# A change to a kernel

A Trainium2 kernel in raw Bass. Each change is traced through the code before it is run; then its result is given, and at the end why.

## The inputs

From the reference program:

~~~python
kernel_name = 'mk_hybrid_d1_jaxref_r4_18c4ee'
~~~

The reference program's inputs, by name, type and shape:

~~~text
L0_attn_a_x: float32 [16, 512, 256]
L0_attn_a_Wq: float32 [256, 256]
L0_attn_a_Wk: float32 [256, 256]
L0_attn_a_Wv: float32 [256, 256]
L0_attn_a_Wo: float32 [256, 256]
L0_attn_b_Wq: float32 [256, 256]
L0_attn_b_bq: float32 [256]
L0_attn_b_Wk: float32 [256, 256]
L0_attn_b_bk: float32 [256]
L0_attn_b_Wv: float32 [256, 256]
L0_attn_b_bv: float32 [256]
L0_attn_b_Wf: float32 [16, 256]
L0_attn_b_bf: float32 [16]
L0_attn_b_Wo: float32 [256, 256]
L0_attn_b_bo: float32 [256]
L0_ffn_router_w: float32 [64, 256]
L0_ffn_w_gate: float32 [64, 256, 192]
L0_ffn_w_up: float32 [64, 256, 192]
L0_ffn_w_down: float32 [64, 192, 256]
L0_ffn_ws_gate_up: float32 [256, 384]
L0_ffn_ws_down: float32 [192, 256]
~~~

## The kernel

This version passes the check below. Parts that the changes do not touch are left out, as marked.

~~~python
import numpy as np
def wait(eng, sem, value):
    if not isinstance(value, int) or value > 0:
        eng.wait_ge(sem, value)
def passed_by(eng, passed):
    eng.sem_inc(passed, 1)
def walk(eng, total, trip, look_back, stages):
    deepest = max(lag for lag, _ in stages)
    lead = trip * -(-(deepest + look_back) // trip)
    def step(s, k, peeled):
        for lag, stage in stages:
            if not peeled or 0 <= s - lag < total:
                stage(s - lag, (k - lag) % trip)
    for s in range(lead):
        step(s, s % trip, True)
    with eng.Fori(lead // trip, total // trip) as i:
        for k in range(trip):
            step(i * trip + k, k, False)
    for s in range(total, total + deepest):
        step(s, s % trip, True)
def turns(n, k, trip):
    return n // trip if isinstance(n, int) else (n - k) // trip
def attention_project(nc, dram, x_in, wq, wk, wv, const, ahead):
    import concourse.bass as bass
    from concourse import mybir
    from contextlib import ExitStack
    fp32, bf16 = mybir.dt.float32, mybir.dt.bfloat16
    ALU, ACT = mybir.AluOpType, mybir.ActivationFunctionType
    P, D, H, DK = 128, 256, 16, 16
    TPB, TRIP = 4, 8
    S = TPB * P
    SEQS = 16
    TILES = SEQS * TPB
    HALF = DK // 2
    with ExitStack() as ctx:
        def sb(name, shape, dt=fp32):
            return ctx.enter_context(nc.sbuf_tensor("a1_" + name, shape, dt))
        def pb(name, shape, dt=fp32):
            return ctx.enter_context(nc.psum_tensor("a1_" + name, shape, dt))
        def sem(name):
            return nc.alloc_semaphore("a1_" + name)
        w_rows = sb("w_rows", [P, 6, D])
        w_qk = sb("w_qk", [P, 2, 2 * D])
        w_v = sb("w_v", [P, 2, D])
        ident = const["ident_sb"]
        cos = sb("cos", [P, TPB, DK])
        sin = sb("sin", [P, TPB, DK])
        minus_half = sb("minus_half", [P, 1])
        eps = sb("eps", [P, 1])
        xt = sb("xt", [P, TRIP, D])
        stats = sb("stats", [P, 2, 6])
        mean_var = sb("mean_var", [P, TPB, 2])
        var_eps = sb("var_eps", [P, 2, 1])
        rstd = sb("rstd", [P, TPB, 1])
        xn = sb("xn", [P, TPB, D])
        xnT = sb("xnT", [P, 2, 2, P])
        rot_cos = sb("rot_cos", [P, 2, 2 * D])
        rot_sin = sb("rot_sin", [P, 2, 2 * D])
        qk = sb("qk", [P, 2, 2 * D])
        v = sb("v", [P, 2, TPB, D])
        rest = sb("rest", [P, 2, 2 * D])
        parts = sb("parts", [P, 2, 3, 4, S], bf16)
        ps_x = pb("ps_x", [P, 2, P])
        ps_qk = [pb(f"ps_qk{u}", [P, 2 * D]) for u in range(2)]
        ps_v = [pb(f"ps_v{u}", [P, D]) for u in range(2)]
        ps_t = [pb(f"ps_t{u}", [P, 4, P]) for u in range(2)]
        const_in, w_turned, w_copied, setup = sem("const_in"), sem("w_turned"), sem("w_copied"), sem("setup")
        x_loaded = [sem(f"x_loaded{k}") for k in range(TRIP)]
        stats_done, mv_done, ve_done, rstd_done, xn_done = (sem(n) for n in ("stats_done", "mv_done", "ve_done", "rstd_done", "xn_done"))
        x_turned, xnT_done, qk_projected, v_projected, v_copied = (sem(n) for n in ("x_turned", "xnT_done", "qk_projected", "v_projected", "v_copied"))
        rot_done, qk_done, qk_turned, high_done, rest_done, mid_done, low_done = (sem(n) for n in (
            "rot_done", "qk_done", "qk_turned", "high_done", "rest_done", "mid_done", "low_done"))
        v_stored = [sem(f"v_stored{u}") for u in range(2)]
        parts_stored = [sem(f"parts_stored{u}") for u in range(2)]
        dve_passed, ahead_loaded = sem("dve_passed"), sem("ahead_loaded")
        block = ctx.enter_context(nc.Block())
        @block.sync
        def _(sp):
            for i, w in enumerate((wq, wk, wv)):
                sp.dma_start(w_rows[:, 2 * i:2 * i + 2, :], w.rearrange("(c p) d -> p c d", p=P)).then_inc(const_in, 16)
            sp.dma_start(ident[:], const["ident"]).then_inc(const_in, 16)
            sp.dma_start(cos[:], const["cos"]).then_inc(const_in, 16)
            sp.dma_start(sin[:], const["sin"]).then_inc(const_in, 16)
            def load(n, k):
                j, u = k % TPB, k % 2
                wait(sp, xn_done, n - TRIP + 1)
                sp.dma_start(xt[:, k, :], x_in[bass.ds(n * P, P), :]).then_inc(x_loaded[k], 16)
            def store_v(n, k):
                if k % TPB == TPB - 1:
                    sp.wait_ge(v_copied, n + 1)
                    first = (n - TPB + 1) * P
                    sp.dma_start(dram["v"][bass.ds(first, S), :].rearrange("(t p) d -> p t d", p=P), v[:, k // TPB]).then_inc(v_stored[k // TPB], 16)
            def store_parts(n, k):
                if k % TPB == TPB - 1:
                    sp.wait_ge(high_done, n + 1)
                    sp.wait_ge(mid_done, n + 1)
                    sp.wait_ge(low_done, n + 1)
                    sp.dma_start(dram["parts"][turns(n, k % TPB, TPB)].rearrange("g p t -> p g t"),
                                 parts[:, k // TPB].rearrange("p k g t -> p (k g) t")).then_inc(parts_stored[k // TPB], 16)
            walk(sp, TILES, TRIP, TRIP, [(0, load), (11, store_v), (14, store_parts)])
            for s in range(2):
                sp.wait_ge(v_stored[s], 16 * SEQS // 2)
                sp.wait_ge(parts_stored[s], 16 * SEQS // 2)
        @block.gpsimd
        def _(pool):
            nc.gpsimd.memset(minus_half[:], -0.5).then_inc(setup, 1)
            nc.gpsimd.memset(eps[:], 1e-5).then_inc(setup, 1)
            pool.wait_ge(setup, 2)
            def inverse_deviation(n, k):
                j, u = k % TPB, k % 2
                pool.wait_ge(mv_done, n + 1)
                nc.gpsimd.tensor_tensor(var_eps[:, u], mean_var[:, j, 1:2], eps[:], ALU.add).then_inc(ve_done, 1)
                pool.wait_ge(ve_done, n + 1)
                nc.gpsimd.tensor_tensor(rstd[:, j], var_eps[:, u], minus_half[:], ALU.pow).then_inc(rstd_done, 1)
            def split(n, k):
                j, u = k % TPB, k % 2
                pool.wait_ge(mid_done, n + 1)
                nc.gpsimd.tensor_tensor(parts[:, k // TPB, 2, :, j * P:(j + 1) * P], rest[:, u, :].rearrange("p (g t) -> p g t", g=4), parts[:, k // TPB, 1, :, j * P:(j + 1) * P],
                                        ALU.subtract).then_inc(low_done, 1)
            def rotated(n, k):
                j, u = k % TPB, k % 2
                pool.wait_ge(rot_done, n + 1)
                wait(pool, qk_turned, n - 1)
                nc.gpsimd.tensor_tensor(qk[:, u, :], rot_cos[:, u, :], rot_sin[:, u, :], ALU.add).then_inc(qk_done, 1)
            walk(pool, TILES, TRIP, TRIP, [(0, inverse_deviation), (4, rotated), (7, split)])
        @block.vector
        def _(dve):
            for i in range(6):
                dve.wait_ge(w_turned, i + 1)
                for c in range(2):
                    dst = w_qk[:, c, i * P:(i + 1) * P] if i < 4 else w_v[:, c, (i - 4) * P:(i - 3) * P]
                    last = nc.vector.tensor_copy(dst, ps_t[i % 2][:, c, :])
                last.then_inc(w_copied, 1)
            def statistics(n, k):
                j, u = k % TPB, k % 2
                dve.wait_ge(x_loaded[k], 16 * (turns(n, k, TRIP) + 1))
                nc.vector.bn_stats(stats[:, u, :], xt[:, k, :]).then_inc(stats_done, 1)
                dve.wait_ge(stats_done, n + 1)
                wait(dve, xn_done, n - 3)
                passed_by(dve, dve_passed)
                nc.vector.bn_aggr(mean_var[:, j, :], stats[:, u, :]).then_inc(mv_done, 1)
            def normalise(n, k):
                j, u = k % TPB, k % 2
                dve.wait_ge(rstd_done, n + 1)
                wait(dve, x_turned, n - 3)
                nc.vector.tensor_scalar(xn[:, j, :], xt[:, k, :], mean_var[:, j, 0:1], rstd[:, j],
                                        ALU.subtract, ALU.mult).then_inc(xn_done, 1)
            def rotate(n, k):
                j, u = k % TPB, k % 2
                if j == 0 and isinstance(n, int) and n == 0:
                    dve.wait_ge(const_in, 16 * 6)
                dve.wait_ge(qk_projected, n + 1)
                wait(dve, qk_done, n - 1)
                heads = ps_qk[u][:].rearrange("p (h d) -> p h d", d=DK)
                turned = rot_sin[:, u, :].rearrange("p (h d) -> p h d", d=DK)
                cos_b = cos[:, j, :].rearrange("p (o d) -> p o d", o=1).to_broadcast([P, 2 * H, DK])
                nc.vector.tensor_tensor(rot_cos[:, u, :].rearrange("p (h d) -> p h d", d=DK), heads, cos_b, ALU.mult)
                for part in range(2):
                    dims = slice(part * HALF, (part + 1) * HALF)
                    sin_b = sin[:, j, dims].rearrange("p (o d) -> p o d", o=1).to_broadcast([P, 2 * H, HALF])
                    last = nc.vector.tensor_tensor(turned[:, :, dims], heads[:, :, 1 - part::2], sin_b, ALU.mult)
                last.then_inc(rot_done, 1)
            def remainder(n, k):
                j, u = k % TPB, k % 2
                dve.wait_ge(high_done, n + 1)
                wait(dve, low_done, n - 1)
                nc.vector.tensor_tensor(rest[:, u, :].rearrange("p (g t) -> p g t", g=4), ps_t[u][:], parts[:, k // TPB, 0, :, j * P:(j + 1) * P],
                                        ALU.subtract).then_inc(rest_done, 1)
            walk(dve, TILES, TRIP, TRIP, [(0, statistics), (4, rotate), (6, remainder), (1, normalise)])
        @block.scalar
        def _(act):
            for held, source in ahead:
                act.dma_start(held, source).then_inc(ahead_loaded, 16)
            def evacuate_x(n, k):
                j, u = k % TPB, k % 2
                act.wait_ge(x_turned, n + 1)
                wait(act, v_projected, n - 1)
                nc.scalar.activation(xnT[:, u], ps_x[:], ACT.Copy).then_inc(xnT_done, 1)
            def evacuate_v(n, k):
                j, u = k % TPB, k % 2
                act.wait_ge(v_projected, n + 1)
                if j == 0:
                    wait(act, v_stored[k // TPB], 16 * turns(n, k, TRIP))
                nc.scalar.activation(v[:, k // TPB, j, :], ps_v[u][:], ACT.Copy).then_inc(v_copied, 1)
            def high(n, k):
                j, u = k % TPB, k % 2
                act.wait_ge(qk_turned, n + 1)
                if j == 0:
                    wait(act, parts_stored[k // TPB], 16 * turns(n, k, TRIP))
                nc.scalar.activation(parts[:, k // TPB, 0, :, j * P:(j + 1) * P], ps_t[u][:], ACT.Copy).then_inc(high_done, 1)
            def middle(n, k):
                j, u = k % TPB, k % 2
                act.wait_ge(rest_done, n + 1)
                nc.scalar.activation(parts[:, k // TPB, 1, :, j * P:(j + 1) * P], rest[:, u, :].rearrange("p (g t) -> p g t", g=4), ACT.Copy).then_inc(mid_done, 1)
            walk(act, TILES, TRIP, TRIP, [(7, middle), (2, evacuate_x), (3, evacuate_v), (5, high)])
            act.wait_ge(ahead_loaded, 16 * len(ahead))
        @block.tensor
        def _(pe):
            pe.wait_ge(const_in, 16 * 6)
            for i in range(6):
                wait(pe, w_copied, i - 1)
                for c in range(2):
                    last = nc.tensor.transpose(ps_t[i % 2][:, c, :], w_rows[:, i, c * P:(c + 1) * P], ident[:])
                last.then_inc(w_turned, 1)
            pe.wait_ge(w_copied, 6)
            def turn_x(n, k):
                j, u = k % TPB, k % 2
                pe.wait_ge(xn_done, n + 1)
                wait(pe, xnT_done, n)
                for c in range(2):
                    last = nc.tensor.transpose(ps_x[:, c, :], xn[:, j, c * P:(c + 1) * P], ident[:])
                last.then_inc(x_turned, 1)
            def project(n, k):
                j, u = k % TPB, k % 2
                pe.wait_ge(xnT_done, n + 1)
                wait(pe, rot_done, n - 1)
                for c in range(2):
                    last = nc.tensor.matmul(ps_qk[u][:], xnT[:, u, c, :], w_qk[:, c, :], start=c == 0, stop=c == 1)
                last.then_inc(qk_projected, 1)
                wait(pe, v_copied, n - 1)
                for c in range(2):
                    last = nc.tensor.matmul(ps_v[u][:], xnT[:, u, c, :], w_v[:, c, :], start=c == 0, stop=c == 1)
                last.then_inc(v_projected, 1)
            def turn_qk(n, k):
                j, u = k % TPB, k % 2
                pe.wait_ge(qk_done, n + 1)
                wait(pe, rest_done, n - 1)
                for g in range(4):
                    last = nc.tensor.transpose(ps_t[u][:, g, :], qk[:, u, g * P:(g + 1) * P], ident[:])
                last.then_inc(qk_turned, 1)
            walk(pe, TILES, TRIP, TRIP, [(2, turn_x), (3, project), (5, turn_qk)])
def attention_mix(nc, dram, x_in, x_out, const):
    import concourse.bass as bass
    from concourse import mybir
    from contextlib import ExitStack
    fp32, bf16 = mybir.dt.float32, mybir.dt.bfloat16
    ALU, ACT, AX = mybir.AluOpType, mybir.ActivationFunctionType, mybir.AxisListType
    P, D, H, DK, S = 128, 256, 16, 16, 512
    SEQS, QT = 16, S // P
    PERIOD = 2 * H
    Q_PARTS = (0, 0, 1, 1, 0, 2)
    K_PARTS = (0, 1, 0, 1, 2, 0)
    SLOTS = len(Q_PARTS)
    K_MAX = SLOTS * DK
    K_ALL = K_MAX + 2
    HALF = H // 2
    VW = 2 * DK
    L_TURN, L_MSPLIT, L_S, L_PV, L_OCOPY, L_OTURN, L_ONORM = 1, 2, 12, 17, 18, 19, 20
    L_ATT = L_ONORM + 1
    with ExitStack() as ctx:
        def sb(name, shape, dt=fp32):
            return ctx.enter_context(nc.sbuf_tensor("a2_" + name, shape, dt))
        def pb(name, shape, dt=fp32):
            return ctx.enter_context(nc.psum_tensor("a2_" + name, shape, dt))
        def sem(name):
            return nc.alloc_semaphore("a2_" + name)
        woT = sb("woT", [P, 2, D])
        ident, wo_rows = const["ident_sb"], const["wo_rows"]
        qs = [sb(f"qs{u}", [P, H, S], bf16) for u in range(2)]
        ks = [sb(f"ks{u}", [P, H, S], bf16) for u in range(2)]
        vs = sb("vs", [P, QT, D])
        va = [sb(f"va{u}", [P, QT, H * VW]) for u in range(2)]
        xr = [sb(f"xr{u}", [P, QT, D]) for u in range(2)]
        row_max = sb("row_max", [P, 2, QT, H])
        m_parts = sb("m_parts", [HALF, 2, 2, S], bf16)
        probs = sb("probs", [P, 2, 4, QT, S])
        o_sb = sb("o_sb", [P, 2, S])
        rden = sb("rden", [P, 2, QT, 4])
        att = sb("att", [P, 2, QT, D])
        attT = sb("attT", [P, 2, 4, P])
        xo = sb("xo", [P, 2, 2, D])
        ps_m = [pb(f"ps_m{u}", [P, S]) for u in range(2)]
        ps_s = [pb(f"ps_s{u}", [P, 2, S]) for u in range(2)]
# ... lines 274 to 356 left out
        def _(pool):
# ... lines 358 to 379 left out
            walk(pool, SEQS, 2, 2, [(0, spread), (2, store)])
# ... lines 381 to 476 left out
        def _(dve):
# ... lines 478 to 488 left out
            def low_max(n, step):
# ... lines 490 to 493 left out
                nc.vector.scalar_tensor_tensor(m_parts[:, f, 1, :], ps_w[0:HALF].rearrange("p a b -> p (a b)"), -1.0, m_parts[:, f, 0, :],
                                               ALU.mult, ALU.subtract).then_inc(m_low, 1)
            def normalise(n, step):
                if n.h % 4 != 3:
                    return
                group = n.k // 4
                dve.wait_ge(o_turned, n.count(PERIOD // 4, group + 1))
                heads = ps_w[:].rearrange("p t (j w) -> p t j w", w=VW)
                nc.vector.reciprocal(rden[:, group % 2], heads[:, :, :, DK]).then_inc(rden_done, 1)
                dve.wait_ge(rden_done, n.count(PERIOD // 4, group + 1))
                h0 = n.h - 3
                dst = att[:, n.u, :, h0 * DK:(h0 + 4) * DK].rearrange("p t (j d) -> p t j d", d=DK)
                over = rden[:, group % 2].rearrange("p t (j o) -> p t j o", o=1).to_broadcast([P, QT, 4, DK])
                nc.vector.tensor_tensor(dst, heads[:, :, :, 0:DK], over, ALU.mult).then_inc(o_normed, 1)
# ... lines 508 to 518 left out
            walk_heads(dve, [(0, maxima(0)), (L_MSPLIT, low_max), (A_PROJ[0] - H + 2, residual(0)), (A_PROJ[1] - H + 2, residual(1)),
                       (L_ONORM, normalise), (0, maxima(1))])
        @block.scalar
        def _(act):
            def high_max(n, step):
# ... lines 524 to 528 left out
                nc.scalar.activation(m_parts[:, f, 0, :], ps_w[0:HALF].rearrange("p a b -> p (a b)"), ACT.Copy, scale=-1.0).then_inc(m_high, 1)
            def exponentials(n, step):
# ... lines 531 to 533 left out
                for half in range(2):
                    act.wait_ge(s_ready, n.count(2 * PERIOD, 2 * n.k + half + 1))
                    nc.scalar.activation(probs[:, group % 2, n.h % 4, 2 * half:2 * half + 2, :], ps_s[half][:], ACT.Exp,
                                         scale=DK ** -0.5).then_inc(exp_done, 1)
# ... lines 538 to 553 left out
def moe_route(nc, tag, dram, x_in, const):
# ... lines 555 to 559 left out
    P, D, T, E, B = 128, 256, 8192, 64, 4
    TILES = T // P
    order = const["order"]
    x_rows, x_turned_all = const["x_rows"], const["x_turned"]
    with ExitStack() as ctx:
        def sb(name, shape, dt=fp32):
            return ctx.enter_context(nc.sbuf_tensor(f"{tag}r_" + name, shape, dt))
        def pb(name, shape, dt=fp32):
            return ctx.enter_context(nc.psum_tensor(f"{tag}r_" + name, shape, dt))
        def sem(name):
            return nc.alloc_semaphore(f"{tag}r_" + name)
# ... lines 571 to 577 left out
        mean_var = sb("mean_var", [P, B, 2])
        var_eps = sb("var_eps", [P, B, 1])
        rstd = sb("rstd", [P, B, 1])
        xn = sb("xn", [P, B, D])
# ... lines 582 to 598 left out
        (stats_done, mv_done, ve_done, rstd_done, xn_done, x_turned, xnT_done, xnT_kept, logits_ready, top_done, logit_done, exp_done, top8_done,
         marked_done, value_done, picked_done, recip_done, gate_done, value_turned, order_done) = (sem(n) for n in (
             "stats_done", "mv_done", "ve_done", "rstd_done", "xn_done", "x_turned", "xnT_done", "xnT_kept", "logits_ready", "top_done", "logit_done",
# ... lines 602 to 605 left out
        def tile(n, k):
            return k % 2 * (TILES // 2) + turns(n, k % 2, 2)
# ... lines 608 to 610 left out
        def _(sp):
# ... lines 612 to 616 left out
            def store_rows(n, k):
                sp.wait_ge(xn_done, n + 1)
                sp.dma_start(rows(dram["rows"], n, k)[:, 0:D], xn[:, k, :]).then_inc(xn_stored[k], 16)
# ... lines 620 to 622 left out
            walk(sp, TILES, B, B, [(0, load), (8, store_rows), (16, store_gates)])
            sp.wait_ge(pad_stored, 16)
            for k in range(B):
                sp.wait_ge(xn_stored[k], 16 * TILES // B)
                sp.wait_ge(gate_stored[k], 16 * TILES // B)
        @block.gpsimd
        def _(pool):
# ... lines 630 to 633 left out
            def inverse_deviation(n, k):
                pool.wait_ge(mv_done, n + 1)
                nc.gpsimd.tensor_tensor(var_eps[:, k], mean_var[:, k, 1:2], eps[:], ALU.add).then_inc(ve_done, 1)
                pool.wait_ge(ve_done, n + 1)
                wait(pool, xn_done, n - B + 1)
                nc.gpsimd.tensor_tensor(rstd[:, k], var_eps[:, k], minus_half[:], ALU.pow).then_inc(rstd_done, 1)
            walk(pool, TILES, B, B, [(0, inverse_deviation)])
        @block.vector
        def _(dve):
            dve.wait_ge(w_turned, 1)
            nc.vector.tensor_copy(rwT[:], ps_x[0][:, :, 0:E]).then_inc(w_copied, 1)
            def statistics(n, k):
                dve.wait_ge(x_loaded[k], 16 * (turns(n, k, B) + 1))
                nc.vector.bn_stats(stats[:, k, :], x_rows[:, bass.ds(tile(n, k), 1), :]).then_inc(stats_done, 1)
            def aggregate(n, k):
                dve.wait_ge(stats_done, n + 1)
                passed_by(dve, dve_passed)
                nc.vector.bn_aggr(mean_var[:, k, :], stats[:, k, :]).then_inc(mv_done, 1)
            def normalise(n, k):
                dve.wait_ge(rstd_done, n + 1)
                wait(dve, x_turned, n - B + 1)
                wait(dve, xn_stored[k], 16 * turns(n, k, B))
                nc.vector.tensor_scalar(xn[:, k, :], x_rows[:, bass.ds(tile(n, k), 1), :], mean_var[:, k, 0:1], rstd[:, k],
                                        ALU.subtract, ALU.mult).then_inc(xn_done, 1)
# ... lines 658 to 660 left out
            def shift(n, k):
                dve.wait_ge(top_done, n + 1)
                wait(dve, exp_done, n - B + 1)
                nc.vector.tensor_scalar(logit[:, k, :], ps_l[k % 2][:], top_logit[:, k], -104.0, ALU.subtract, ALU.max).then_inc(logit_done, 1)
# ... lines 665 to 672 left out
            def values(n, k):
                dve.wait_ge(marked_done, n + 1)
                wait(dve, value_turned, n - B + 1)
                nc.vector.tensor_scalar(value[:, k, :], marked[:, k, :], MARK / 2, rank_value[:, bass.ds(n, 1)], ALU.is_lt, ALU.mult).then_inc(value_done, 1)
            def pick(n, k):
# ... lines 678 to 680 left out
                nc.vector.scalar_tensor_tensor(picked[:, k, :], marked[:, k, :], MARK / 2, expd[:, k, :], ALU.is_lt, ALU.mult,
# ... lines 682 to 685 left out
            walk(dve, TILES, B, B, [(0, statistics), (10, invert), (9, pick), (9, values), (8, mark), (7, eight_largest),
                                    (0, aggregate), (6, shift), (5, maximum), (1, normalise)])
        @block.scalar
        def _(act):
            def evacuate_x(n, k):
                act.wait_ge(x_turned, n + 1)
# ... lines 692 to 694 left out
            def gates(n, k):
                act.wait_ge(recip_done, n + 1)
                wait(act, gate_stored[k], 16 * turns(n, k, B))
                nc.scalar.activation(gate[:, k, :], picked[:, k, :], ACT.Copy, scale=total[:, k]).then_inc(gate_done, 1)
# ... lines 699 to 706 left out
            walk(act, TILES, B, B, [(3, evacuate_x), (7, exponential), (11, put_order), (11, gates)])
            act.wait_ge(order_done, TILES)
            act.wait_ge(xnT_kept, TILES)
        @block.tensor
        def _(pe):
# ... lines 712 to 715 left out
            def turn_x(n, k):
                pe.wait_ge(xn_done, n + 1)
                wait(pe, xnT_kept, n - 1)
                for c in range(2):
                    last = nc.tensor.transpose(ps_x[k % 2][:, c, :], xn[:, k, c * P:(c + 1) * P], ident[:])
                last.then_inc(x_turned, 1)
# ... lines 722 to 732 left out
            walk(pe, TILES, B, B, [(3, turn_x), (4, logits), (10, turn_values)])
def moe_shared(nc, tag, x_out, const):
# ... lines 735 to 739 left out
    P, D, T, E, SF, CAP = 128, 256, 8192, 64, 192, 128
    SR = SF - P
    S = 512
    ROUNDS, B = CAP // 8, 4
    assert T // S == ROUNDS
    order, slots, x_rows, x_turned = const["order"], const["slots"], const["x_rows"], const["x_turned"]
    with ExitStack() as ctx:
        def sb(name, shape, dt=fp32):
            return ctx.enter_context(nc.sbuf_tensor(f"{tag}s_" + name, shape, dt))
        def pb(name, shape, dt=fp32):
            return ctx.enter_context(nc.psum_tensor(f"{tag}s_" + name, shape, dt))
        def sem(name):
            return nc.alloc_semaphore(f"{tag}s_" + name)
# ... lines 753 to 780 left out
        def _(sp):
# ... lines 782 to 784 left out
            walk(sp, ROUNDS, B, B, [(0, store)])
# ... lines 786 to 788 left out
        def _(pe):
            def gate_up(r, k):
                wait(pe, silu_done, 2 * (r - 1))
                for i in range(3):
                    for c in range(2):
                        last = nc.tensor.matmul(ps_h[k % 2][i][:], w_gu[:, c, i, :], x_turned[:, c, bass.ds(r * S, S)], start=c == 0, stop=c == 1)
# ... lines 795 to 804 left out
            walk(pe, ROUNDS, B, B, [(0, gate_up), (1, down)])
# ... lines 806 to 811 left out
        def _(act):
# ... lines 813 to 829 left out
            walk(act, ROUNDS, B, B, [(0, silu), (1, keep), (1, copy_down)])
        @block.gpsimd
        def _(pool):
            def hidden(r, k):
                wait(pool, down_done, 2 * (r - 1))
                for i, n in enumerate((P, SR)):
                    pool.wait_ge(silu_done, 2 * r + i + 1)
                    nc.gpsimd.tensor_tensor(hT[0:n, k % 2, i, :], act_g[0:n, k % 2, i, :], up[0:n, k % 2, i, :], ALU.mult).then_inc(h_done, 1)
# ... lines 838 to 842 left out
            walk(pool, ROUNDS, B, B, [(0, hidden), (1, add)])
        @block.vector
        def _(dve):
            def find(r, k):
                wait(dve, top_removed, r)
                wait(dve, top_kept, r - B + 1)
                passed_by(dve, dve_passed)
                nc.vector.max(top8[:, k, :], order[:]).then_inc(top_found, 1)
            def remove(r, k):
                dve.wait_ge(top_found, r + 1)
                passed_by(dve, dve_passed)
                nc.vector.match_replace(order[:], top8[:, k, :], order[:], 0.0).then_inc(top_removed, 1)
            walk(dve, ROUNDS, B, B, [(0, find), (0, remove)])
            dve.wait_ge(first_turned, 1)
            nc.vector.tensor_copy(halves[:], ps_t).then_inc(halves_done, 1)
            dve.wait_ge(second_reversed, 1)
            dve.wait_ge(halves_done, 1)
            nc.vector.scalar_tensor_tensor(more[:], halves[:, 0:E], 0.5, ps_r, ALU.is_lt, ALU.mult).then_inc(more_done, 1)
            dve.wait_ge(more_done, 1)
            nc.vector.tensor_tensor(taken[:], halves[:, 0:E], more[:], ALU.add).then_inc(taken_done, 1)
            dve.wait_ge(taken_done, 1)
            nc.vector.tensor_scalar(empty[:], taken[:], 0.5, spare_row[:], ALU.is_lt, ALU.mult).then_inc(empty_done, 1)
            nc.vector.tensor_scalar(number[:], taken[:], -1.0, float(T), ALU.mult, ALU.add).then_inc(number_done, 1)
            dve.wait_ge(empty_done, 1)
            dve.wait_ge(number_done, 1)
            nc.vector.tensor_tensor(slots[:], number[:], empty[:], ALU.add).then_inc(slots_done, 1)
            dve.wait_ge(slots_done, 1)
def moe_experts(nc, tag, dram, x_out, w_gate, w_up, w_down, const):
    import concourse.bass as bass
    from concourse import mybir
    from contextlib import ExitStack
    fp32, u32 = mybir.dt.float32, mybir.dt.uint32
    ALU, ACT = mybir.AluOpType, mybir.ActivationFunctionType
    P, D, T, E, F, B = 128, 256, 8192, 64, 192, 8
    FR = F - P
    slots = const["slots"]
    with ExitStack() as ctx:
        def sb(name, shape, dt=fp32):
            return ctx.enter_context(nc.sbuf_tensor(f"{tag}e_" + name, shape, dt))
        def pb(name, shape, dt=fp32):
            return ctx.enter_context(nc.psum_tensor(f"{tag}e_" + name, shape, dt))
        def sem(name):
            return nc.alloc_semaphore(f"{tag}e_" + name)
        ident = const["ident_sb"]
        w_gu = sb("w_gu", [P, B, 2, 2 * F])
        w_d = sb("w_d", [P, B, 2, D])
        index = sb("index", [P, B, 1], u32)
        xg = sb("xg", [P, B, D + E])
        xgT = sb("xgT", [P, 2, 2, P])
        act_g = sb("act_g", [P, 2, 2, P])
        hT = sb("hT", [P, 2, 2, P])
        y = sb("y", [P, B, D])
        ps_x = [pb(f"ps_x{u}", [P, 2, P]) for u in range(2)]
        ps_h = [pb(f"ps_h{u}", [P, 3, P]) for u in range(2)]
        ps_y = [pb(f"ps_y{u}", [P, D]) for u in range(2)]
        w_loaded = [sem(f"w_loaded{k}") for k in range(B)]
        gathered = [sem(f"gathered{k}") for k in range(B)]
        index_done, x_turned, xT_done, h_ready, silu_done, h_done, y_ready, y_done, scattered = (sem(n) for n in (
            "index_done", "x_turned", "xT_done", "h_ready", "silu_done", "h_done", "y_ready", "y_done", "scattered"))
        pool_passed = sem("pool_passed")
        block = ctx.enter_context(nc.Block())
        @block.sync
        def _(sp):
            def load(e, k):
                wait(sp, y_ready, e - B + 1)
                for i, w in enumerate((w_gate, w_up)):
                    sp.dma_start(w_gu[:, k, :, i * F:(i + 1) * F], w[bass.ds(e, 1)].rearrange("o (c p) f -> p (o c) f", p=P)).then_inc(w_loaded[k], 16)
                sp.dma_start(w_d[:, k, 0:1, :], w_down[bass.ds(e, 1), 0:P].rearrange("o p d -> p o d")).then_inc(w_loaded[k], 16)
                sp.dma_start(w_d[0:FR, k, 1:2, :], w_down[bass.ds(e, 1), P:F].rearrange("o p d -> p o d")).then_inc(w_loaded[k], 16)
            walk(sp, E, B, B, [(0, load)])
        @block.gpsimd
        def _(pool):
            def gather(e, k):
                wait(pool, y_done, e - B + 1)
                nc.gpsimd.tensor_copy(index[:, k], slots[:, bass.ds(e, 1)]).then_inc(index_done, 1)
                pool.wait_ge(index_done, e + 1)
                passed_by(pool, pool_passed)
                pool.indirect_dma_start(xg[:, k, :], None, dram["rows"][:, :], bass.IndirectOffsetOnAxis(index[:, k], 0)).then_inc(gathered[k], 16)
            def scatter(e, k):
                pool.wait_ge(y_done, e + 1)
                wait(pool, scattered, 16 * e)
                passed_by(pool, pool_passed)
                pool.indirect_dma_start(x_out[:, :], bass.IndirectOffsetOnAxis(index[:, k], 0), y[:, k, :], None,
                                        compute_op=ALU.add).then_inc(scattered, 16)
            walk(pool, E, B, B, [(7, scatter), (0, gather)])
            pool.wait_ge(scattered, 16 * E)
        @block.tensor
        def _(pe):
            def turn(e, k):
                u = k % 2
                pe.wait_ge(gathered[k], 16 * (turns(e, k, B) + 1))
                wait(pe, xT_done, e - 1)
                for c in range(2):
                    last = nc.tensor.transpose(ps_x[u][:, c, :], xg[:, k, c * P:(c + 1) * P], ident[:])
                last.then_inc(x_turned, 1)
            def gate_up(e, k):
                u = k % 2
                pe.wait_ge(w_loaded[k], 64 * (turns(e, k, B) + 1))
                pe.wait_ge(xT_done, e + 1)
                wait(pe, h_done, e - 1)
                for i in range(3):
                    for c in range(2):
                        last = nc.tensor.matmul(ps_h[u][:, i, :], w_gu[:, k, c, i * P:(i + 1) * P], xgT[:, u, c, :], start=c == 0, stop=c == 1)
                last.then_inc(h_ready, 1)
            def down(e, k):
                u = k % 2
                pe.wait_ge(h_done, e + 1)
                wait(pe, y_done, e - 1)
                nc.tensor.matmul(ps_y[u][:], hT[:, u, 0, :], w_d[:, k, 0, :], start=True, stop=False)
                last = nc.tensor.matmul(ps_y[u][:], hT[0:FR, u, 1, :], w_d[0:FR, k, 1, :], start=False, stop=True)
                last.then_inc(y_ready, 1)
            walk(pe, E, B, B, [(2, turn), (3, gate_up), (4, down)])
        @block.scalar
        def _(act):
            def copy_x(e, k):
                u = k % 2
                act.wait_ge(x_turned, e + 1)
                wait(act, h_ready, e - 1)
                nc.scalar.activation(xgT[:, u], ps_x[u][:], ACT.Copy).then_inc(xT_done, 1)
            def silu(e, k):
                u = k % 2
                act.wait_ge(h_ready, e + 1)
                wait(act, h_done, e - 1)
                nc.scalar.activation(act_g[:, u, 0, :], ps_h[u][:, 0, :], ACT.Silu)
                nc.scalar.activation(act_g[0:FR, u, 1, :], ps_h[u][0:FR, 1, :], ACT.Silu).then_inc(silu_done, 1)
            walk(act, E, B, B, [(2, copy_x), (3, silu)])
        @block.vector
        def _(dve):
            def hidden(e, k):
                u = k % 2
                dve.wait_ge(silu_done, e + 1)
                wait(dve, y_ready, e - 1)
                nc.vector.tensor_tensor(hT[0:FR, u, 0, :], act_g[0:FR, u, 0, :], ps_h[u][FR:P, 1, :], ALU.mult)
                nc.vector.tensor_tensor(hT[FR:P, u, 0, :], act_g[FR:P, u, 0, :], ps_h[u][0:FR, 2, :], ALU.mult)
                nc.vector.tensor_tensor(hT[0:FR, u, 1, :], act_g[0:FR, u, 1, :], ps_h[u][FR:P, 2, :], ALU.mult).then_inc(h_done, 1)
            def weigh(e, k):
                u = k % 2
                dve.wait_ge(y_ready, e + 1)
                wait(dve, scattered, 16 * (e - B + 1))
                nc.vector.tensor_scalar(y[:, k, :], ps_y[u][:], xg[:, k, bass.ds(e + D, 1)], None, ALU.mult).then_inc(y_done, 1)
            walk(dve, E, B, B, [(3, hidden), (4, weigh)])
def forget_attention(nc, x_in, x_out, const):
    import concourse.bass as bass
    from concourse import mybir
    from contextlib import ExitStack
    fp32 = mybir.dt.float32
    ALU, ACT = mybir.AluOpType, mybir.ActivationFunctionType
    P, D, H, DK, B = 128, 256, 16, 16, 8
    STEPS, COLS, GROUPS = 16, 8, 64
    VW = 2 * DK
    VF = D + H
    L_NORM, L_TURN, L_PROJ, L_BIAS, L_NEG, L_EXP, L_PHI, L_LOG, L_QK = 1, 2, 3, 4, 5, 6, 7, 8, 8
    L_BD, L_LSUM, L_DECAY, L_EXPAND, L_S, L_PV, L_ROWS, L_ADD_ROWS, L_OUT = 9, 9, 9, 9, 10, 11, 10, 11, 12
    with ExitStack() as ctx:
        def sb(name, shape, dt=fp32):
            return ctx.enter_context(nc.sbuf_tensor("b_" + name, shape, dt))
        def pb(name, shape, dt=fp32):
            return ctx.enter_context(nc.psum_tensor("b_" + name, shape, dt))
        def sem(name):
            return nc.alloc_semaphore("b_" + name)
# ... lines 1003 to 1014 left out
        xt = sb("xt", [P, B, D])
        stats = sb("stats", [P, B, 6])
        mean_var = sb("mean_var", [P, B, 2])
        var_eps = sb("var_eps", [P, B, 1])
        rstd = sb("rstd", [P, B, 1])
        xn = sb("xn", [P, B, D])
# ... lines 1021 to 1052 left out
        (stats_done, mv_done, ve_done, rstd_done, xn_done, x_turned, xnT_done, qk_ready, vf_ready, qk_biased, v_biased, f_biased,
         neg_done, low_done, abs_done, exp_done, f_exp_done, f_log_done, phi_done, log_done, qk_turned, bd_done, kT_done, upto_done,
         sums_ready, decay_done, spread_done, s_ready, weight_done, o_ready, o_copied, o_turned, den_done, att_done, att_turned,
         attT_done, out_ready, rows_ready, added) = (sem(n) for n in (
             "stats_done", "mv_done", "ve_done", "rstd_done", "xn_done", "x_turned", "xnT_done", "qk_ready", "vf_ready", "qk_biased",
# ... lines 1058 to 1065 left out
        def _(sp):
            def load(n, k):
                wait(sp, xn_done, n - B + 1)
                sp.dma_start(xt[:, k, :], group_rows(x_in, n)).then_inc(x_loaded[k], 16)
# ... lines 1070 to 1075 left out
            walk(sp, GROUPS, B, B, [(0, load), (L_ROWS, load_rows), (L_OUT + 3, store)])
# ... lines 1077 to 1079 left out
        def _(pool):
# ... lines 1081 to 1085 left out
            def inverse_deviation(n, k):
                pool.wait_ge(mv_done, n + 1)
                nc.gpsimd.tensor_tensor(var_eps[:, k], mean_var[:, k, 1:2], eps[:], ALU.add).then_inc(ve_done, 1)
                pool.wait_ge(ve_done, n + 1)
                wait(pool, xn_done, n - B + 1)
                nc.gpsimd.tensor_tensor(rstd[:, k], var_eps[:, k], minus_half[:], ALU.pow).then_inc(rstd_done, 1)
            def log_gates(n, k):
                pool.wait_ge(log_done, n + 1)
                wait(pool, sums_ready, n - 1)
                nc.gpsimd.tensor_tensor(log_upto[:, k % 2], log_f[:, k, :].rearrange("p (h o) -> p h o", o=1).to_broadcast([P, H, STEPS]),
                                        upto[:].rearrange("p (o t) -> p o t", o=1).to_broadcast([P, H, STEPS]), ALU.mult).then_inc(upto_done, 1)
            def expand(n, k):
                pool.wait_ge(decay_done, n + 1)
                wait(pool, weight_done, 4 * (n - 1))
                nc.gpsimd.tensor_tensor(spread[:, k % 2].rearrange("p h t c -> p (h t) c"),
                                        decay[:, k % 2].rearrange("p h (t o) -> p (h t) o", o=1).to_broadcast([P, H * STEPS, COLS]),
                                        own[:].rearrange("p (o t) -> p o t", o=1).to_broadcast([P, H, P]), ALU.mult).then_inc(spread_done, 1)
# ... lines 1103 to 1105 left out
            walk(pool, GROUPS, B, B, [(0, inverse_deviation), (L_LOG, log_gates), (L_ADD_ROWS, rows), (L_EXPAND, expand)])
        @block.vector
        def _(dve):
# ... lines 1109 to 1116 left out
            def statistics(n, k):
                dve.wait_ge(x_loaded[k], 16 * (turns(n, k, B) + 1))
                nc.vector.bn_stats(stats[:, k, :], xt[:, k, :]).then_inc(stats_done, 1)
            def aggregate(n, k):
                dve.wait_ge(stats_done, n + 1)
                passed_by(dve, dve_passed)
                nc.vector.bn_aggr(mean_var[:, k, :], stats[:, k, :]).then_inc(mv_done, 1)
            def normalise(n, k):
                dve.wait_ge(rstd_done, n + 1)
                wait(dve, x_turned, n - B + 1)
                nc.vector.tensor_scalar(xn[:, k, :], xt[:, k, :], mean_var[:, k, 0:1], rstd[:, k],
                                        ALU.subtract, ALU.mult).then_inc(xn_done, 1)
# ... lines 1129 to 1138 left out
            def negative_part(n, k):
# ... lines 1140 to 1145 left out
                nc.vector.scalar_tensor_tensor(abs_f[:, k, :], low_f[:, k, :], 2.0, z_f[:, k, :], ALU.mult, ALU.subtract).then_inc(abs_done, 1)
            def features(n, k):
# ... lines 1148 to 1151 left out
                nc.vector.tensor_tensor(log_f[:, k, :], low_f[:, k, :], abs_f[:, k, :], ALU.subtract).then_inc(log_done, 1)
            def block_queries(n, k):
                dve.wait_ge(kT_done, n + 1)
                wait(dve, s_ready, 4 * (n - 1))
                for half in range(2):
                    last = nc.vector.tensor_tensor(q_bd[:, k % 2, half], ps_t[:, half, :].rearrange("p (o t) -> p o t", o=1).to_broadcast([P, COLS, P]),
                                                   head_rows[:].rearrange("p (j o) -> p j o", o=1).to_broadcast([P, COLS, P]), ALU.mult)
                last.then_inc(bd_done, 1)
            def weigh(i):
                def stage(n, k):
# ... lines 1162 to 1166 left out
                    nc.vector.tensor_tensor(weight[:, k % 2, heads, :], ps_s[i % 2][:], spread[:, k % 2, heads].rearrange("p h t c -> p h (t c)"),
                                            ALU.mult).then_inc(weight_done, 1)
                return stage
            def divide(n, k):
# ... lines 1171 to 1177 left out
                nc.vector.tensor_tensor(att[:, k % 2, :].rearrange("p (h d) -> p h d", d=DK), heads[:, :, 0:DK],
                                        den[:, k % 2, :].rearrange("p (h o) -> p h o", o=1).to_broadcast([P, H, DK]), ALU.mult).then_inc(att_done, 1)
# ... lines 1180 to 1184 left out
            walk(dve, GROUPS, B, B, [(0, statistics), (0, aggregate), (L_OUT, divide), (L_S, weigh(0)), (L_S, weigh(1)), (L_BIAS, add_bias),
                                     (L_NORM, normalise), (L_S, weigh(2)), (L_PHI, features), (L_BD, block_queries), (L_S, weigh(3)),
                                     (L_OUT, add), (L_NEG, negative_part)])
        @block.scalar
        def _(act):
            def evacuate_x(n, k):
                act.wait_ge(x_turned, n + 1)
                wait(act, vf_ready, n - B + 1)
                nc.scalar.activation(xnT[:, k], ps_xl[:, 0, :].rearrange("p (c t) -> p c t", c=2), ACT.Copy).then_inc(xnT_done, 1)
            def exponentials(n, k):
# ... lines 1195 to 1199 left out
                nc.scalar.activation(abs_f[:, k, :], abs_f[:, k, :], ACT.Ln, bias=1.0).then_inc(f_log_done, 1)
# ... lines 1201 to 1216 left out
            walk(act, GROUPS, B, B, [(L_BD, copy_keys), (L_EXP, exponentials), (L_TURN, evacuate_x), (L_OUT, copy_att), (L_PV, copy_output),
                                     (L_DECAY, decays)])
        @block.tensor
        def _(pe):
# ... lines 1221 to 1231 left out
            def turn_x(n, k):
                pe.wait_ge(xn_done, n + 1)
                wait(pe, xnT_done, n)
                wait(pe, decay_done, n + L_TURN - L_LSUM)
                for c in range(2):
                    last = nc.tensor.transpose(ps_xl[:, 0, c * P:(c + 1) * P], xn[:, k, c * P:(c + 1) * P], ident[:])
                last.then_inc(x_turned, 1)
# ... lines 1239 to 1296 left out
            walk(pe, GROUPS, B, B, [(L_OUT, turn_output), (L_S, scores(0)), (L_S, scores(1)), (L_TURN, turn_x), (L_OUT, turn_att),
                                    (L_S, scores(2)), (L_PV, mix_values), (L_LSUM, sum_logs), (L_OUT, project_out), (L_S, scores(3)),
                                    (L_PROJ, project), (L_QK, turn_qk)])
def held_constants(nc, ctx, a):
    from concourse import mybir
    fp32 = mybir.dt.float32
    P, D, E, SF, STEPS = 128, 256, 64, 192, 16
# ... lines 1304 to 1325 left out
    for name, parts in (("b_qk", "qk"), ("b_vf", "vf"), ("b_o", "o")):
        tile, at = hold(name, [P, sum(a["L0_attn_b_b" + m].shape[0] for m in parts)]), 0
        for m in parts:
            bias = a["L0_attn_b_b" + m]
            n = bias.shape[0]
            ahead.append((tile[:, at:at + n], bias.rearrange("(o n) -> o n", o=1).to_broadcast([P, n])))
# ... lines 1332 to 1335 left out
def program(nc, a):
# ... lines 1337 to 1339 left out
    P, D, T, E, SEQS, S = 128, 256, 8192, 64, 16, 512
# ... lines 1341 to 1347 left out
    x2 = scratch("x2", (T + SPARE, D))
    def mixture(tag, x_in, x_out):
        with nc.sbuf_tensor(tag + "_slots", [P, E], u32) as slots:
            with (nc.sbuf_tensor(tag + "_order", [P, T // 2], fp32) as order,
                  nc.sbuf_tensor(tag + "_x_rows", [P, T // P, D], fp32) as x_rows,
                  nc.sbuf_tensor(tag + "_x_turned", [P, D // P, T], fp32) as x_turned):
                const = dict(held, order=order, x_rows=x_rows, x_turned=x_turned, slots=slots)
# ... lines 1355 to 1373 left out
def constants():
    P, S, DK, T = 128, 512, 16, 8192
# ... lines 1376 to 1410 left out
~~~

## The check

Each version is built for the chip and then run in the instruction-level simulator with its race detector on. The run must end, and the outputs must be finite and agree with the reference within bounds. A version can fail by a data race, a semaphore race, a deadlock, NaN or inf, wrong values, a read of memory that it has not written, or a refusal by the build. The simulator fills memory that was never written with NaN and refuses most reads of bytes that still belong to an earlier tile.

## Change 1, to the kernel above

~~~diff
--- before.py
+++ after.py
@@ -920,7 +920,7 @@
                 pool.indirect_dma_start(xg[:, k, :], None, dram["rows"][:, :], bass.IndirectOffsetOnAxis(index[:, k], 0)).then_inc(gathered[k], 16)
             def scatter(e, k):
                 pool.wait_ge(y_done, e + 1)
-                wait(pool, scattered, 16 * e)
+                wait(pool, scattered, 16 * (e - 1))
                 passed_by(pool, pool_passed)
                 pool.indirect_dma_start(x_out[:, :], bass.IndirectOffsetOnAxis(index[:, k], 0), y[:, k, :], None,
                                         compute_op=ALU.add).then_inc(scattered, 16)
~~~

### Trace

1. The diff has one hunk, in `attention`-independent code: `scatter(e, k)` of `moe_experts`, on the gpsimd queue. `wait(pool, scattered, 16 * e)` becomes `wait(pool, scattered, 16 * (e - 1))`. It touches the semaphore `scattered` (one for all experts), the DRAM tensor `x_out`, the slots `y[:, k, :]` and `index[:, k]`. No shape, bank or operand changes.

2. Who increments `scattered`: only `pool.indirect_dma_start(x_out[:, :], ..., compute_op=ALU.add).then_inc(scattered, 16)`. Who waits on it: this line, `weigh` on the vector queue with `wait(dve, scattered, 16 * (e - B + 1))`, and the tail `pool.wait_ge(scattered, 16 * E)`.

3. First trips by hand. `walk(pool, E, B, B, [(7, scatter), (0, gather)])`: deepest 7, look_back 8, trip 8, so lead = 8 * ceil(15/8) = 16. At s=7 scatter(0) runs: value -16, no wait. At s=8 scatter(1): value 0, no wait; before the change it was 16. At s=9 scatter(2): waits 16; before, 32. A middle trip, scatter(30): waits 464, where 480 have been issued in full by scatters 0..29. The last, scatter(63), waits 992 out of 1008 issued.

4. Does something else hold scatter(1) until scatter(0) has landed? Between them on the Pool queue stand gather(8) and the waits of scatter(1). Gather(8) has `wait(pool, y_done, 1)`, met already, then `index_done` 9, then the gather DMA, which is not waited for on this queue. Scatter(1) has `pool.wait_ge(y_done, 2)`. `y_done` comes from `weigh(1)`, whose scattered wait is 16 * (1 - 8 + 1), negative and skipped. So nothing on that path waits for scatter(0)'s completion.

5. A later path: weigh(8) waits `scattered` 16 * 1, weigh(e) waits 16 * (e - 7). For scatter(e), y_done e+1 thus implies about e-7 scatters landed. The predecessor e-1 is not among them. Scatter(e) and scatter(e-1) may be in flight together from e=1 on.

6. Do the two touch the same bytes? Both are read-modify-writes of `x_out` with rows chosen by `index[:, k]`. A token picked by two experts can be in both index lists; the route picks several experts per token (`top8_done`, and the per-expert column `xg[:, k, bass.ds(e + D, 1)]` as gate). So the same row of `x_out` can be named by neighbouring experts. The Trainium skill's page on DMA bandwidth and descriptors states that an accumulate reads its destination and writes it later with nothing holding the bytes in between, so another accumulate landing there is lost, and that DMAs on one queue are not ordered. The queue therefore does not close this.

7. Are the rows perhaps disjoint in the simulator's sense? The static access pattern is `x_out[:, :]`, the whole tensor; the index is data. With 64 experts of capacity 128 over 8192 tokens, several experts per token, adjacent experts sharing at least one row in 63 pairs is near certain. Either granularity gives overlap. Spare rows for empty slots also enter: `spare_row` is per partition, added for empty slots, so partition p of two experts with an empty slot p names the same spare row, another overlap.

8. Is it also a semaphore race? Question: can the wait for 16 * (e - 1) be met by increments of different DMAs? At scatter(2) the wait is 16 while scatters 0 and 1 are both in flight. Each DMA's increments come from 16 engines, and the skill's DMA page says that when two DMAs in flight share a semaphore, a wait can pass through the later one's partial increments. So value 16 may be met with parts of scatter 1 counted before scatter 0 is done. In the simulator, if the increment arrives as 16 at once, either scatter(0) or scatter(1) can meet it. The same ambiguity reaches `weigh(8)`, waiting 16, where the before version always had at most one scatter in flight.

9. Which is met first? The unordered pair scatter(0)/scatter(1) on `x_out` is present when scatter(1) is issued, at s=8. The ambiguous wait is first reached at scatter(2), s=9. Is the accumulate pair treated by the detector as commuting? The printed lines do not say; the DMA page makes it a real loss, not a commuting add. If it were exempt, the semaphore race would still stand.

10. Other places: the tail wait 16 * 64 still needs all; no wait was raised, so no deadlock. `index[:, k]` reuse: gather(e+8) follows scatter(e) only by `y_done`, and this pre-exists and is not altered by the hunk.

11. Forecast: two accumulating scatters into `x_out` in flight without order comes first, at scatter(1), on every schedule. The shared-semaphore ambiguity at scatter(2) comes later. Lost additions would come after both. A data race is the expected report.

Verdict before the run: it fails with a data race (chance of passing: 6 in 100).

### Result

The version failed with a data race.

~~~text
RaceCondition: Single-core race (core 0)
READ(x2) without proper synchronization with prior op WRITE(x2) that updates m1e_scattered to 16, but this READ only waited on m1e_scattered >= 0 since its last clear or decrement (192 increments before that are not counted). Both are SDMA packets (numbered per (queue, engine) ring, over the whole run, in the order their producers registered them): prior is packet #39 on SWDGE queue 0 (qPoolDynamic) engine 1; current is packet #41 on SWDGE queue 0 (qPoolDynamic) engine 0: different SDMA engines of one queue, and nothing but a waited semaphore orders packets across engines. Remedy: wait the ear [cut]
Prior Instruction I-8693 :  PL DMACopy out=[dt.float32@x2_set:[[256, 8320], [1, 256]]] in=[dt.float32@m1e_y_set:[[2048, 128], [1, 256]], dt.uint32@m1e_index_set:[[8, 128], [1, 1]], R[Pool_last_index_8691]] queue=qPoolDynamic mode=Copy oob_is_err=True cce_op=AluOpType.add single_packet=False ant_dge_precooked=False  update:S[m1e_scattered]+=16
Current Instruction I-8704 :  PL DMACopy out=[dt.float32@x2_set:[[256, 8320], [1, 256]]] in=[dt.float32@m1e_y_set+256:[[2048, 128], [1, 256]], dt.uint32@m1e_index_set+1:[[8, 128], [1, 1]], R[Pool_last_index_8702]] queue=qPoolDynamic mode=Copy oob_is_err=True cce_op=AluOpType.add single_packet=False ant_dge_precooked=False  update:S[m1e_scattered]+=16
~~~

## Why change 1 failed

Another version passed the same check. Against the failing version (the hunks that bear on the fault; 5 others are left out):

~~~diff
--- before.py
+++ after.py
@@ -920,7 +926,7 @@
                 pool.indirect_dma_start(xg[:, k, :], None, dram["rows"][:, :], bass.IndirectOffsetOnAxis(index[:, k], 0)).then_inc(gathered[k], 16)
             def scatter(e, k):
                 pool.wait_ge(y_done, e + 1)
-                wait(pool, scattered, 16 * (e - 1))
+                wait(pool, scattered, 16 * e)
                 passed_by(pool, pool_passed)
                 pool.indirect_dma_start(x_out[:, :], bass.IndirectOffsetOnAxis(index[:, k], 0), y[:, k, :], None,
                                         compute_op=ALU.add).then_inc(scattered, 16)
~~~

`scatter` adds into `x_out` with `compute_op=ALU.add`, so each DMA reads rows of x2 and writes them later. With `wait(pool, scattered, 16 * (e - 1))`, scatter(1) computes 0 and waits for nothing. The message names this pair: I-8693 reads `m1e_y_set` (slot 0) and I-8704 reads `m1e_y_set+256` with `m1e_index_set+1` (slot 1), which "only waited on m1e_scattered >= 0". Both stand on qPoolDynamic, on engines 1 and 0.

The rule comes from the message and from the Trainium skill's page on DMA bandwidth and descriptors: being on one queue does not order DMAs across engines, a completed semaphore wait does, and nothing holds a row between an accumulate's read and its write.

The other ways round do not help. `y_done` 2 comes from weigh(1), whose `scattered` value is 16 * (1 - 8 + 1) = -96 and is skipped.

The repair restores `wait(pool, scattered, 16 * e)`, so scatter(1) waits for 16 and only one scatter is ever in flight. That cures the fault. A chip could be harmed wherever two neighbouring experts name one row, because one addition is lost if its write lands between the other's read and write. The printed routing code makes a shared row likely. Not run on a chip.

The trace in hindsight. Steps 3 to 6 decided it: value 0 at scatter(1), no other path, and an unheld read-modify-write.

Step 4 is false: "stand gather(8)" with "`index_done` 9". The list puts scatter first, so gather(7) lies between, with `y_done` value 0 (no wait) and `index_done` 8.

Step 10 is false: "follows scatter(e) only by `y_done`" and "not altered by the hunk". Scatter(e+1) precedes gather(e+8) in the same step, and its old wait 16 * (e + 1) covered scatter(e)'s use of `index[:, k]`. The change drops that cover; not run, and restored in the passing version.

Step 7's shared rows are partly a guess, since top-k lines are left out. The shared-count ambiguity of step 8 was not reported and is absent from the passing version. The result settles step 9's doubt: accumulates are not exempt.

To carry over. When a wait between accumulating DMAs to one DRAM tensor is loosened by one, compute its value for the second DMA and look for another completion wait on the first. Check also which slot reuses later on that queue relied on the same wait.
